# A change to a kernel

A Trainium2 kernel in raw Bass. Each change is traced through the code before it is run; then its result is given, and at the end why.

## The inputs

From the reference program:

~~~python
kernel_name = 'mk_prb_d4_jaxref_r8_c8f0d7'
~~~

The reference program's inputs, by name, type and shape:

~~~text
L0_attn_hidden_states: float32 [4, 1024, 256]
L0_attn_w_qkv: float32 [768, 256]
L0_attn_b_qkv: float32 [768]
L0_ffn_Wsh_up: float32 [2, 256, 128]
L0_ffn_Wsh_down: float32 [2, 128, 256]
L0_ffn_Wrt_up: float32 [16, 256, 128]
L0_ffn_Wrt_down: float32 [16, 128, 256]
L0_ffn_W_router: float32 [256, 16]
L1_attn_wq: float32 [256, 256]
L1_attn_wk: float32 [256, 256]
L1_attn_wv: float32 [256, 256]
L1_attn_wo: float32 [256, 256]
L1_attn_lq1: float32 [32]
L1_attn_lk1: float32 [32]
L1_attn_lq2: float32 [32]
L1_attn_lk2: float32 [32]
L1_ffn_gate_cp: float32 [2033]
L1_ffn_up_cp: float32 [2033]
L1_ffn_down_cp: float32 [2033]
L2_attn_norm1_w: float32 [256]
L2_attn_norm1_b: float32 [256]
L2_attn_norm2_w: float32 [256]
L2_attn_norm2_b: float32 [256]
L2_attn_time_decay: float32 [256]
L2_attn_time_faaaa: float32 [256]
L2_attn_Wr: float32 [256, 256]
L2_attn_Wk: float32 [256, 256]
L2_attn_Wv: float32 [256, 256]
L2_attn_Wo: float32 [256, 256]
L2_attn_time_mix_r: float32 [1, 1, 256]
L2_attn_time_mix_k: float32 [1, 1, 256]
L2_attn_time_mix_v: float32 [1, 1, 256]
L2_attn_Wcr: float32 [256, 256]
L2_attn_Wck: float32 [256, 768]
L2_attn_Wcv: float32 [768, 256]
L2_attn_cm_mix: float32 [1, 1, 256]
L2_ffn_w_gate_up: float32 [2048, 256]
L2_ffn_w_proj: float32 [256, 1024]
L3_attn_w_qkv: float32 [768, 256]
L3_attn_b_qkv: float32 [768]
L3_attn_w_out: float32 [256, 256]
L3_attn_b_out: float32 [256]
L3_ffn_gate_w: float32 [8, 256]
L3_ffn_w_up: float32 [704, 256]
L3_ffn_w_gate: float32 [704, 256]
L3_ffn_w_down: float32 [256, 704]
L3_ffn_up_A: float32 [8, 16, 256]
L3_ffn_up_B: float32 [8, 704, 16]
L3_ffn_gate_A: float32 [8, 16, 256]
L3_ffn_gate_B: float32 [8, 704, 16]
L3_ffn_down_A: float32 [8, 16, 704]
L3_ffn_down_B: float32 [8, 256, 16]
~~~

## The kernel

This version passes the check below. Parts that the changes do not touch are left out, as marked.

~~~python
import concourse.bass as bass
from concourse import mybir
from contextlib import ExitStack, contextmanager
import numpy as np
F32 = mybir.dt.float32
F16 = mybir.dt.float16
BF16 = mybir.dt.bfloat16
F32R = mybir.dt.float32r
U32 = mybir.dt.uint32
ALU = mybir.AluOpType
ACT = mybir.ActivationFunctionType
AX = mybir.AxisListType
RMAX = bass.bass_isa.ReduceOp.max
RADD = bass.bass_isa.ReduceOp.add
B, S, D = 4, 1024, 256
P = 128
H = P // 2
NT = S // P
KD = D // P
CH = 512
NC = S // CH
TC = CH // P
HD = 16
NM = 16
LN_EPS = 1e-5
RMS_EPS = 1.1920929e-07
# ... lines 27 to 31 left out
F1 = 1024
F2 = 768
# ... lines 34 to 38 left out
ARENA = 49584
# ... lines 40 to 45 left out
class Memory:
    pass
# ... lines 48 to 50 left out
        sems = [ctx.enter_context(nc.semaphore(n)) for n in names]
# ... lines 52 to 56 left out
class Steps:
    def __init__(self, engine, sem):
        self.engine, self.sem, self.count = engine, sem, 0
    def __call__(self, instruction):
        self.count += 1
        instruction.then_inc(self.sem, 1)
        self.engine.wait_ge(self.sem, self.count)
# ... lines 64 to 68 left out
def tiles_of(dram):
    return dram.rearrange("b (t p) n -> p (b t) n", p=P)
def fetch_next(sp, m, src, batch):
    sp.sem_clear(m.x_in)
    for chunk_stored in m.stored:
        sp.sem_clear(chunk_stored)
    sp.dma_start(m.x[:, :, :], tiles_of(src)[:, bass.ds(batch * NT + NT, NT), :]).then_inc(m.x_in, 16)
# ... lines 76 to 83 left out
    def __init__(self, tensor, start=0):
        self.tensor, self.at = tensor, start
# ... lines 86 to 94 left out
def setup_constants(nc, m, f, io):
    with stage(nc, "cleared", "selected", "psum_cleared", "tables_in", "zeroed", pool=True) as \
            (block, cleared, selected, psum_cleared, tables_in, zeroed):
        @block.gpsimd
        def _(pool):
# ... lines 100 to 118 left out
            def place(out, compare, fill, base, pattern, channel_multiplier=1):
                nonlocal n
                pool.affine_select(out=out, in_=out, compare_op=compare, fill=fill, base=base, pattern=pattern,
                                   channel_multiplier=channel_multiplier).then_inc(selected, 1)
                n += 1
                pool.wait_ge(selected, n)
# ... lines 125 to 141 left out
        def _(dve):
            dve.memset(m.ps[:, :, :], 0.0).then_inc(psum_cleared, 1)
            dve.wait_ge(selected, 1)
            dve.tensor_copy(m.ident_h[:, :], m.ident[:, :])
            dve.tensor_copy(m.ident_b[:, :], m.ident[:, :])
        @block.sync
        def _(sp):
            sp.dma_start(m.x[:, :, :], rows(io.x[0])).then_inc(m.x_in, 16)
            for c in range(NC):
                sp.dma_start(m.sums[B, c * CH:(c + 1) * CH, :], io.x[B, c * CH:(c + 1) * CH, :]).then_inc(m.stored[c], 16)
# ... lines 152 to 160 left out
def load_weights(nc, m, early, early_in, late=(), late_in=None, fetch=None):
    with stage(nc) as (block,):
        @block.sync
        def _(sp):
            for i in range(0, len(early), 2):
                sp.dma_start(*early[i]).then_inc(early_in[i] if isinstance(early_in, list) else early_in, 16)
            if fetch is not None:
                sp.wait_ge(m.x_in, 16)
                sp.sem_clear(m.x_in)
                sp.dma_start(m.x[:, :, :], rows(fetch[0])).then_inc(m.x_in, 16)
            for dst, src in late[0::2]:
                sp.dma_start(dst, src).then_inc(late_in, 16)
        @block.scalar
        def _(act):
            for i in range(1, len(early), 2):
                act.dma_start(*early[i]).then_inc(early_in[i] if isinstance(early_in, list) else early_in, 16)
            for dst, src in late[1::2]:
# ... lines 178 to 199 stand in the diff
        for t in range(NT):
            dve.wait_ge(self.stats, t + 1)
            dve.bn_aggr(self.var[:, t, :], self.st[:, t, :]).then_inc(self.std_in, 1)
        dve.wait_ge(self.std_in, NT)
        dve.tensor_scalar(self.veps, self.var[:, :, 1], LN_EPS, None, ALU.add).then_inc(self.std_in, 1)
        dve.wait_ge(self.std_done, 1)
        dve.reciprocal(self.rstd, self.std).then_inc(self.rstd_in, 1)
        dve.wait_ge(self.rstd_in, 1)
        for t in range(NT):
            dve.tensor_scalar(self.dst[:, t, :], src[:, t, :], self.var[:, t, 0:1], self.rstd[:, t:t + 1],
                              ALU.subtract, ALU.mult).then_inc(self.normed, 1)
        if self.bias is not None:
            dve.wait_ge(self.normed, NT)
            dve.wait_ge(*weights)
            dve.tensor_tensor(src[:, :, :], src[:, :, :], self.bias[:, :].unsqueeze(1).broadcast_to([P, NT, D]), ALU.add)
    def tensor(self, pe):
        for t in range(NT):
            pe.wait_ge(self.normed, t + 1)
            for k in range(KD):
                at = (2 * k + t % 2) * P
# ... lines 220 to 222 left out
    def scalar(self, act):
        m = self.m
        if self.fetched:
            act.wait_ge(m.x_in, 16)
            for t in range(0, NT, 2):
                if t % TC == 0:
                    act.wait_ge(m.stored[t // TC], 16)
                act.activation(self.src[:, t:t + 2, :], m.x[:, t:t + 2, :], ACT.Copy).then_inc(self.src_in, 1)
        act.wait_ge(self.std_in, NT + 1)
        act.activation(self.std, self.veps, ACT.Sqrt).then_inc(self.std_done, 1)
        for i in range(NT // 2):
            act.wait_ge(self.turned, 2 * (i + 1))
            cols = slice(2 * i * P, 2 * (i + 1) * P)
            pair = m.ps[:, self.bank + i, :].rearrange("p (k n) -> p k n", k=KD)
            if self.scale_w is None:
                act.activation(self.dst_t[:, :, cols], pair, ACT.Identity).then_inc(self.stored, 1)
            else:
                for k in range(KD):
# ... lines 241 to 280 stand in the diff
    lag = 2 + behind
    def sums(t):
        return m.small[:, (t % 2) * gh:(t % 2 + 1) * gh]
    def roots(t):
        return m.small[:, (2 + t % 2) * gh:(3 + t % 2) * gh]
    half = HD // 2
# ... lines 287 to 293 left out
    n_norm = len(Normalisation.SEMAPHORES)
    with stage(nc, *names, *Normalisation.SEMAPHORES, *(Routing.SEMAPHORES if routed is not None else ()), pool=True) as \
            (block, proj, taken, steps, pool_done, rotated, hi, stacked, turned, stored,
             cleared, rms_in, rms_std, squared, *norm_sems):
        routing = Routing(m, routed, w_router, norm_sems[n_norm:]) if routed is not None else None
        norm_sems = norm_sems[:n_norm]
        norm = Normalisation(m, m.acc, a.xn, m.xn_t, norm_sems, fetched=True, bias=out_bias)
# ... lines 301 to 303 left out
        def _(pe):
            def turn(t):
                pe.wait_ge(stacked, 2 * (t + 1))
                if t >= 2:
                    pe.wait_ge(stored, t - 1)
# ... lines 309 to 316 left out
            for t in range(NT):
                if t >= 2:
                    pe.wait_ge(taken, 2 * (t - 1))
                pe.wait_ge(norm.stored, t // 2 + 1)
                if t == 2:
                    pe.wait_ge(norm.stored, NT // 2)
# ... lines 323 to 355 left out
            def mean_squares(t):
                ss = sums(t)
                dve.wait_ge(squared, t + 1)
                step(dve.tensor_reduce(ss, a.t1[:, t % 2, :].rearrange("p (h c) -> p h c", c=HD), AX.X, ALU.add))
                dve.tensor_scalar(ss, ss, 1.0 / HD, RMS_EPS, ALU.mult, ALU.add).then_inc(rms_in, 1)
# ... lines 361 to 444 left out
    SEMAPHORES = ("score_pair_in", "score_pair_out", "max_steps", "max_split", "max_rows_set_0", "max_rows_set_1")
# ... lines 446 to 449 left out
        self.items, self.done = [], {}
# ... lines 451 to 479 left out
        before = [i for i in range(n) if self.banks[i] == self.banks[n]]
# ... lines 481 to 488 left out
        _, g, j, qt, c = self.items[n]
        w = min(CH, (qt + 1) * P - c * CH)
        diag = qt // TC == c
        pair = g * self.maps // 2 + j
# ... lines 493 to 503 left out
    def step(self, dve, instruction):
        self.step_count += 1
        instruction.then_inc(self.steps, 1)
        dve.wait_ge(self.steps, self.step_count)
# ... lines 508 to 525 left out
        _, g, j, qt, c = self.items[n]
# ... lines 527 to 550 left out
def attention(nc, m, a, maps, width, wout, out_scale, batch, fetch=None, store=None, routed=None):
# ... lines 552 to 576 left out
    with stage(nc, "scored", "exped", "masked", "summed", "evac", "turned", "steps", "given", "y_turned", "y_stored",
# ... lines 578 to 592 left out
        def _(sp):
            if fetch is not None:
                fetch_next(sp, m, fetch, batch)
            if store is not None:
                store_sums(sp, m, store, batch, added)
# ... lines 598 to 650 left out
            def project(t):
                pe.wait_ge(y_stored, t + 1)
                for k in range(KD):
                    last = pe.matmul(m.ps[:, project_bank(t), D:2 * D], a.yt[:, t % 2, k * P:(k + 1) * P], wout[:, k, :],
                                     start=(k == 0), stop=(k == KD - 1))
                last.then_inc(projected, 1)
# ... lines 657 to 691 left out
        def _(dve):
# ... lines 693 to 703 left out
            def give(t, half):
# ... lines 705 to 722 left out
                else:
                    vd = 2 * HD
                    pair = sums.rearrange("p (h s) c -> p h s c", s=2)
# ... lines 726 to 770 left out
def attention_memory(m, ar, heads, vd, groups, ring):
# ... lines 772 to 791 left out
    a.t2 = pre.take(2, 512)
    a.qs = pre.take(2, NM * 64, dtype=F16)
    a.ks = pre.take(2, NM * 64, dtype=F16)
    a.scratch_end, a.end = pre.at, ar.at
    pre = Arena(ar.tensor, key_place)
    a.xn = pre.take(NT, D)
# ... lines 798 to 803 stand in the diff
    f.inter = ar.take(3, CH)
    f.gate = ar.take(2, CH)
    ar = Arena(parts)
    f.x = ar.take(2, KD, S, dtype=F32R)
    f.h = ar.take(2, 2, F1 // P, CH, dtype=F32R)
    return f
def gated_ffn(nc, m, f, wg, wu, wd, rms, batch, store):
    ni = F1 // P
    units = NC * ni
    with stage(nc, "x_high", "x_low", "upped", "silued", "gated", "high", "low", "square_even", "square_odd", "summed",
# ... lines 814 to 816 left out
        ms, root, inv = (m.small[:, i * NT:(i + 1) * NT] for i in range(3))
        def sums(c):
# ... lines 819 to 823 left out
        def _(sp):
            store_sums(sp, m, store, batch, added)
        @block.tensor
        def _(pe):
            def up(n):
                c, i = divmod(n, ni)
                if n >= 3:
                    pe.wait_ge(gated, n - 2)
                if i == 0:
                    pe.wait_ge(x_low, KD * (c + 1))
                for j, w in enumerate((wg, wu)):
                    terms = [(k, q) for k in range(KD) for q in products]
# ... lines 836 to 839 left out
                    last.then_inc(upped, 1)
            def sum_squares(c):
                pe.wait_ge(summed, (ni - 1) * (c + 1))
# ... lines 843 to 845 left out
                last.then_inc(sumsq, 1)
            def down(c):
                pe.wait_ge(low, ni * (c + 1))
                if rms and c < NC - 1:
                    sum_squares(c)
                for j in range(TC):
                    if rms and c == NC - 1 and j == 2:
                        pe.wait_ge(gated, units)
# ... lines 854 to 860 left out
                    terms = [(i, q) for i in range(ni) for q in products]
# ... lines 862 to 873 left out
        def _(act):
            def split_x(c):
                for k in range(KD):
                    act.activation(f.x[:, 0, k, c * CH:(c + 1) * CH], m.xn_t[:, k, c * CH:(c + 1) * CH],
                                   ACT.Copy).then_inc(x_high, 1)
            def split(n):
                c, i = divmod(n, ni)
                act.wait_ge(gated, n + 1)
                act.activation(f.h[:, 0, c % 2, i, :], f.inter[:, n % 3, :], ACT.Copy).then_inc(high, 1)
            def roots(c):
                act.wait_ge(ms_in, c + 1)
                act.activation(root[:, c * TC:(c + 1) * TC], ms[:, c * TC:(c + 1) * TC], ACT.Sqrt).then_inc(rms_done, 1)
# ... lines 886 to 903 left out
            def split_x(c):
                for k in range(KD):
                    dve.wait_ge(x_high, KD * c + k + 1)
                    cols = slice(c * CH, (c + 1) * CH)
                    dve.tensor_tensor(f.x[:, 1, k, cols], m.xn_t[:, k, cols], f.x[:, 0, k, cols].bitcast(F32),
                                      ALU.subtract).then_inc(x_low, 1)
            def split(n):
                c, i = divmod(n, ni)
                dve.wait_ge(high, n + 1)
                dve.tensor_tensor(f.h[:, 1, c % 2, i, :], f.inter[:, n % 3, :], f.h[:, 0, c % 2, i, :].bitcast(F32),
                                  ALU.subtract).then_inc(low, 1)
            def mean_squares(c):
                cols = slice(c * TC, (c + 1) * TC)
                dve.wait_ge(sumsq, c + 1)
                dve.tensor_scalar(ms[:, cols], sums(c), 1.0 / F1, RMS_EPS, ALU.mult, ALU.add).then_inc(ms_in, 1)
                dve.wait_ge(rms_done, c + 1)
                step(dve.reciprocal(inv[:, cols], root[:, cols]))
# ... lines 921 to 978 left out
    SEMAPHORES = ("logits", "route_steps", "shifted", "exped", "chosen", "ranked")
    PARTS = 5
    def __init__(self, m, f, w_router, sems):
        self.m, self.f, self.w_router = m, f, w_router
        self.logits, self.steps, self.shifted, self.exped, self.chosen, self.ranked = sems
# ... lines 984 to 992 left out
        self.bank = bank
# ... lines 994 to 1005 left out
    def scalar(self, act):
        act.wait_ge(self.shifted, 1)
        act.activation(self.f.prob[:, :, :], self.f.prob[:, :, :], ACT.Exp).then_inc(self.exped, 1)
    def vector(self, dve, part, bank=None):
# ... lines 1010 to 1018 left out
        step = self.step
# ... lines 1020 to 1080 left out
        rest = len(mp.items) - ahead
# ... lines 1082 to 1265 left out
        for n, (kind, t) in enumerate(tiles):
# ... lines 1267 to 1334 left out
        def _(pool):
            for i, (n, win, out) in enumerate(units):
                pool.wait_ge(stored, 2 * (i + 1))
                pool.tensor_tensor(out[1], f.whole[:, i % 2, :, :], out[0].bitcast(F32), ALU.subtract).then_inc(split, 1)
# ... lines 1339 to 1342 left out
        def _(sp):
            for i, src in enumerate((io.lq1, io.lk1, io.lq2, io.lk2)):
                sp.dma_start(f.lqk[:, i, :], src.partition_broadcast(P)).then_inc(lam_in, 16)
# ... lines 1346 to 1356 left out
        def _(act):
            act.wait_ge(dots, 1)
            act.activation(m.small[:, 2:4], m.small[:, 0:2], ACT.Exp).then_inc(exped, 1)
def ternary_weights(nc, m, f, wgu, wp, parts_in, parts_done):
    parts = f.raw.shape[1]
    ng = f.raw.shape[2] // GROUP
    with stage(nc, "steps", "ready", "turned", "stored") as (block, steps, ready, turned, stored):
        @block.vector
        def _(dve):
# ... lines 1366 to 1368 left out
            for i in range(parts):
# ... lines 1370 to 1383 left out
                dve.sem_inc(ready, 1)
# ... lines 1385 to 1399 left out
        def _(pe):
            for u in range(len(outs)):
                pe.wait_ge(ready, part_of[u] + 1)
                if u >= 4:
                    pe.wait_ge(stored, u - 3)
# ... lines 1405 to 1409 left out
        def _(act):
            for u in range(len(outs)):
                act.wait_ge(turned, u + 1)
                act.activation(outs[u], m.ps[:, u % 4, :].bitcast(BF16)[:, 0:4 * P].rearrange("p (i n) -> p i n", n=P),
                               ACT.Copy).then_inc(stored, 1)
# ... lines 1415 to 1417 left out
        def _(dve):
            dve.wait_ge(*weights)
            dve.tensor_scalar(w.omix[:, :, :], w.mix[:, :, :], -1.0, 1.0, ALU.mult, ALU.add)
        @block.scalar
        def _(act):
            act.wait_ge(*weights)
            act.activation(w.decay[:, :], w.td[:, :], ACT.Exp).then_inc(steps, 1)
            act.wait_ge(steps, 1)
            act.activation(w.decay[:, :], w.decay[:, :], ACT.Exp, scale=-1.0)
            act.activation(w.bonus[:, :], w.tf[:, :], ACT.Exp)
def mixed_with_last(dve, step, out, h_t, mix, omix, j):
    for k in range(KD):
        step(dve.tensor_scalar(out[:, k, :], h_t[:, k, 0:S], omix[:, j, k:k + 1], None, ALU.mult))
        ins = dve.scalar_tensor_tensor(out[:, k, :], h_t[:, k, 1:S + 1], mix[:, j, k:k + 1], out[:, k, :],
                                       ALU.mult, ALU.add)
# ... lines 1433 to 1486 stand in the diff
                step(dve.tensor_tensor_scan(f.st[:, k, :], w.decay[:, k:k + 1].broadcast_to([P, S]), f.kk[:, k, :],
# ... lines 1488 to 1556 stand in the diff
            (block, logits, kept, steps, maxes, maxes_all, shifted, exped, sums, sums_all, spread, turned):
        tw = f.tw[:, :, :]
        by_slot = tw.rearrange("p t r -> p r t")
        @block.tensor
        def _(pe):
            for t in range(NT):
# ... lines 1563 to 1577 left out
        def _(act):
            act.wait_ge(shifted, 1)
            act.activation(tw, tw, ACT.Exp).then_inc(exped, 1)
            for n in range(8):
                r, kind, c = n // 4, n // 2 % 2, n % 2
                act.wait_ge(turned, n + 1)
                dst = (f.oh, f.wb)[kind]
                act.activation(dst[:, r, c * CH:(c + 1) * CH], m.ps[:, n, :], ACT.Copy)
        @block.gpsimd
        def _(pool):
            pool.wait_ge(maxes, 1)
            pool.partition_all_reduce(f.red_all[:, 0:2], f.red[:, 0:2], P, RMAX).then_inc(maxes_all, 1)
            pool.wait_ge(sums, 1)
            pool.partition_all_reduce(f.red_all[:, 2:4], f.red[:, 2:4], P, RADD).then_inc(sums_all, 1)
        @block.vector
        def _(dve):
# ... lines 1594 to 1599 left out
            dve.wait_ge(steps, step.count)
# ... lines 1601 to 1605 left out
            dve.wait_ge(steps, step.count)
# ... lines 1607 to 1662 left out
                        mp.tensor_share(pe, ("first", n))
# ... lines 1664 to 1698 left out
                        mp.tensor_share(pe, ("down", q))
# ... lines 1700 to 1707 left out
                mp.tensor_share(pe, ("second", n))
# ... lines 1709 to 1717 left out
        def _(act):
            def silu(n, r):
                act.wait_ge((firsts, seconds)[r], n + 1)
                if n >= 1:
                    act.wait_ge(gated, 2 * (n - 1) + r + 1)
                act.activation(f.s[:, r, :], part(n, 0), ACT.Silu).then_inc(silued, 1)
            for n in range(units):
                silu(n, 0)
                silu(n, 1)
# ... lines 1727 to 1793 left out
        def _(sp):
            fetch_next(sp, m, fetch, batch)
            mp.sync_rows(sp)
def program(nc, io, out):
    with ExitStack() as ctx:
        def sb(name, shape, dt=F32):
            return ctx.enter_context(nc.sbuf_tensor(name, shape, dt))
        m = Memory()
        m.ps = ctx.enter_context(nc.psum_tensor("ps", [P, 8, CH], F32))
        m.x = sb("x_next", [P, NT, D])
        m.sums = nc.dram_tensor("sums", (B + 1, S, D), F32, kind="Internal").ap()
        m.x_in = ctx.enter_context(nc.semaphore("next_in"))
        m.stored = [ctx.enter_context(nc.semaphore(f"sums_stored_{c}")) for c in range(NC)]
# ... lines 1807 to 1812 left out
        m.ones_col = sb("ones_col", [P, 1])
# ... lines 1814 to 1818 left out
        m.small = sb("small", [P, 8 * NM])
        m.norm = sb("norm", [P, 2, 11 * NT])
# ... lines 1821 to 1832 left out
        def place(name, words, dt=F32):
            with nc.sbuf_tensor(name, [P, words], dt) as tensor:
                yield tensor
# ... lines 1836 to 1840 left out
        with place("arena0", ARENA) as arena:
# ... lines 1842 to 1857 left out
            xn = ar.take(NT, D)
# ... lines 1859 to 1888 left out
        fixed, split = 2 * NT * D + 3 * KD * D + KD * D + 4 * NM * HD, 6 * KD * F1
        rest = ARENA - fixed - split
        with place("arena1", fixed) as arena, place("weight_parts1", split, F32R) as parts:
# ... lines 1892 to 1896 left out
            wg = [ar.take(KD, F1, dtype=F32R) for _ in range(2)]
            wu = [ar.take(KD, F1, dtype=F32R) for _ in range(2)]
            wd = [ar.take(F1 // P, D, dtype=F32R) for _ in range(2)]
# ... lines 1900 to 1904 left out
            with place("making1", rest) as making:
# ... lines 1906 to 1914 left out
                spline_weights(nc, m, f, io, wg, wu, wd)
                lambda_scalar(nc, m, f, io)
            with nc.Fori(0, B) as b:
                with place("attention1", rest) as data:
                    a = attention_memory(m, Arena(data), NM // 2, 2 * HD, NM // 2, 6)
                    attention_operands(nc, m, a, None, wqkv, None, turn, True, NM // 2, 2 * HD, (early_in, early_done))
# ... lines 1921 to 1927 stand in the diff
            w = Memory()
            w.wr, w.wk, w.wv, w.wo, w.wcr = (ar.take(KD, D) for _ in range(5))
            w.wck = ar.take(KD, F2)
            w.wcv = ar.take(F2 // P, D)
            w.mix = ar.take(4, KD)
            w.omix = ar.take(4, KD)
            w.td, w.tf, w.decay, w.bonus, w.n1w, w.n1b, w.n2w, w.n2b = (ar.take(KD) for _ in range(8))
            ar = Arena(parts)
            wgu = ar.take(KD, 2 * F1, dtype=F32R)
            wp = ar.take(F1 // P, D, dtype=F32R)
# ... lines 1938 to 1943 left out
            with place("making2", rest) as making:
                part = 8 * D
# ... lines 1946 to 1952 left out
                f.sc = ar.take(part // GROUP, dtype=BF16)
                early = [(f.raw[:, i, h * part // 2:(h + 1) * part // 2].rearrange("p (t n) -> p t n", n=D),
                          rows(io.w_gate_up[8 * P * i + 4 * P * h:8 * P * i + 4 * P * (h + 1), :]))
                         for i in range(2) for h in range(2)]
                early += [(f.raw[:, 2, h * F1:(h + 1) * F1], io.w_proj[h * P:(h + 1) * P, :]) for h in range(2)]
                load_weights(nc, m, early, [raw_in[i] for i in range(3) for h in range(2)], late, late_in, fetch=m.sums)
# ... lines 1959 to 1988 stand in the diff
            bqkv = ar.take(3 * D)
            wo = ar.take(KD, D)
            bo = ar.take(D)
            w = Memory()
            w.up = ar.take(KD, M3 * P)
            w.gate = ar.take(KD, M3 * P)
# ... lines 1995 to 2022 left out
            at = ar.at
# ... lines 2024 to 2040 left out
            def _(sp):
                for chunk_stored in m.stored:
                    sp.wait_ge(chunk_stored, 16)
def rotation_tables(sign, n):
    inv = 1.0 / 10000.0 ** (np.arange(0, HD, 2, dtype=np.float32) / HD)
# ... lines 2046 to 2049 left out
def spline_grid(n_ctrl):
# ... lines 2051 to 2055 left out
    parts = [0.5 * (-f + 2 * f ** 2 - f ** 3), 0.5 * (2 - 5 * f ** 2 + 3 * f ** 3),
# ... lines 2057 to 2069 left out
    order = np.concatenate([(h + j * HD).ravel() for j in range(3)])
# ... lines 2071 to 2096 left out
    order = np.concatenate([qk, np.arange(2 * D, 3 * D)])
# ... lines 2098 to 2127 left out
~~~

## The check

Each version is built for the chip and then run in the instruction-level simulator with its race detector on. The run must end, and the outputs must be finite and agree with the reference within bounds. A version can fail by a data race, a semaphore race, a deadlock, NaN or inf, wrong values, a read of memory that it has not written, or a refusal by the build. The simulator fills memory that was never written with NaN and refuses most reads of bytes that still belong to an earlier tile.

## Change 1, to the kernel above

~~~diff
--- before.py
+++ after.py
@@ -178,22 +178,23 @@
                 act.dma_start(dst, src).then_inc(late_in, 16)
 class Normalisation:
     SEMAPHORES = ("src_in", "stats", "std_in", "std_done", "rstd_in", "normed", "tile_turned", "pair_stored")
-    def __init__(self, m, src, dst, dst_t, sems, fetched=False, bias=None, scale_w=None, scale_b=None, after=None):
+    def __init__(self, m, src, dst, dst_t, sems, fetched=False, bias=None, scale_w=None, scale_b=None, ready=None,
+                 place=0):
         self.m, self.src, self.dst, self.dst_t, self.fetched, self.bias = m, src, dst, dst_t, fetched, bias
         self.scale_w, self.scale_b = scale_w, scale_b
-        self.after = after
-        self.bank = 4 if after is None else 0
+        self.ready = ready
+        self.bank = 4
         (self.src_in, self.stats, self.std_in, self.std_done, self.rstd_in, self.normed, self.turned,
          self.stored) = sems
-        small = m.norm[:, 0 if after is None else 1, :]
+        small = m.norm[:, place, :]
         self.var = small[:, 0:2 * NT].rearrange("p (t c) -> p t c", c=2)
         self.st = small[:, 2 * NT:8 * NT].rearrange("p (t c) -> p t c", c=6)
         self.std, self.rstd, self.veps = (small[:, i * NT:(i + 1) * NT] for i in range(8, 11))
     def vector(self, dve, weights=None):
         src = self.src
         for t in range(NT):
-            if self.after is not None:
-                dve.wait_ge(self.after.normed, t + 1)
+            if self.ready is not None:
+                dve.wait_ge(self.ready, t + 1)
             if self.fetched and t % 2 == 0:
                 dve.wait_ge(self.src_in, t // 2 + 1)
             dve.bn_stats(self.st[:, t, :], src[:, t, :]).then_inc(self.stats, 1)
@@ -241,40 +242,6 @@
                     last = act.activation(self.dst_t[:, k, cols], pair[:, k, :], ACT.Identity,
                                           bias=self.scale_b[:, k:k + 1], scale=self.scale_w[:, k:k + 1])
                 last.then_inc(self.stored, 1)
-def normalise(nc, m, src, dst, dst_t, **options):
-    with stage(nc, *Normalisation.SEMAPHORES) as (block, *sems):
-        norm = Normalisation(m, src, dst, dst_t, sems, **options)
-        @block.vector
-        def _(dve):
-            norm.vector(dve)
-        @block.tensor
-        def _(pe):
-            norm.tensor(pe)
-        @block.scalar
-        def _(act):
-            norm.scalar(act)
-def normalise_twice(nc, m, f, scale_w, scale_b):
-    n = len(Normalisation.SEMAPHORES)
-    seconds = [f"second_{name}" for name in Normalisation.SEMAPHORES]
-    with stage(nc, *Normalisation.SEMAPHORES, *seconds, pool=True) as (block, *sems):
-        first = Normalisation(m, m.acc, f.xn, m.xn_t, sems[:n], fetched=True)
-        second = Normalisation(m, f.xn, f.n, f.h_t[:, :, 1:S + 1], sems[n:], scale_w=scale_w, scale_b=scale_b,
-                               after=first)
-        @block.vector
-        def _(dve):
-            first.vector(dve)
-            second.vector(dve)
-        @block.tensor
-        def _(pe):
-            first.tensor(pe)
-            second.tensor(pe)
-        @block.scalar
-        def _(act):
-            first.scalar(act)
-            second.scalar(act)
-        @block.gpsimd
-        def _(pool):
-            pool.memset(f.h_t[:, :, 0:1], 0.0)
 def attention_operands(nc, m, a, out_bias, wqkv, bias, table, rms, heads, vd, weights, routed=None, w_router=None):
     gh = 2 * NM
     behind = 1 if rms else 0
@@ -798,6 +765,7 @@
     return a
 GATED_WORDS = 5 * CH
 FFN_PARTS = 2 * KD * S + 4 * F1 // P * CH
+MIXING_PARTS = 2 * KD * S + 2 * F1 // P * CH
 def gated_memory(data, parts):
     f = Memory()
     ar = Arena(data)
@@ -1433,54 +1401,296 @@
         if k == 0:
             step(ins)
     return ins
-def time_mix(nc, m, f, w, batch, fetch):
-    order = (("k", w.wk, 1), ("v", w.wv, 2), ("r", w.wr, 0))
-    with stage(nc, "mixed", "steps", "proj", "k_kept", "kv_made", "r_kept", "wkv", "outed", "added", "summed") as \
-            (block, mixed, steps, proj, k_kept, kv_made, r_kept, wkv, outed, added, summed):
+def mixing_layer(nc, m, f, w, wg, wu, wd, batch, sums):
+    ni, nf = F1 // P, F2 // P
+    norm_names = Normalisation.SEMAPHORES
+    n_norm = len(norm_names)
+    with stage(nc, "mixed", "steps", "proj", "k_kept", "kv_made", "r_kept", "wkv", "outed", "summed", "rest_added",
+               "gate_in", "gated", "upped", "squared", "downed", "scaled", "mix_added",
+               "x_high", "x_low", "pair_in", "silued", "joined", "high", "low", "square", "square_summed", "ffn_downed",
+               "ffn_added", "sumsq", "ms_in", "rms_done", "first_column", *[f"{n}_{i}" for i in range(3) for n in norm_names], pool=True) as \
+            (block, mixed, steps, proj, k_kept, kv_made, r_kept, wkv, outed, summed, rest_added,
+             gate_in, gated, upped, squared, downed, scaled, mix_added,
+             x_high, x_low, pair_in, silued, joined, high, low, square, square_summed, ffn_downed,
+             ffn_added, sumsq, ms_in, rms_done, first_column, *norm_sems):
+        n_sems = [norm_sems[i * n_norm:(i + 1) * n_norm] for i in range(3)]
+        first = Normalisation(m, m.acc, f.xn, m.xn_t, n_sems[0], fetched=True)
+        second = Normalisation(m, f.xn, f.n, f.h_t[:, :, 1:S + 1], n_sems[1], scale_w=w.n1w, scale_b=w.n1b,
+                               ready=first.normed, place=1)
+        third = Normalisation(m, f.xn, f.n, f.h_t[:, :, 1:S + 1], n_sems[2], scale_w=w.n2w, scale_b=w.n2b,
+                              ready=summed)
+        ms, root, inv = (m.small[:, i * NT:(i + 1) * NT] for i in range(3))
+        order = (("k", w.wk, 1), ("v", w.wv, 2), ("r", w.wr, 0))
+        def turn_of(kind, n):
+            return {"up": n + 2 * (n // ni), "squares": 8 + 10 * n, "down": 9 + 10 * n}[kind]
+        def pair(kind, n):
+            return 2 * (turn_of(kind, n) % 2)
+        def chunk(c):
+            return slice(c * CH, (c + 1) * CH)
         @block.sync
         def _(sp):
-            fetch_next(sp, m, fetch, batch)
+            sp.wait_ge(first.src_in, NT // 2)
+            fetch_next(sp, m, sums, batch)
+            for t, (done, count) in ((0, (mix_added, TC)), (TC, (ffn_added, NT))):
+                sp.wait_ge(done, count)
+                sp.dma_start(tiles_of(sums)[:, bass.ds(batch * NT + t, TC), :], m.acc[:, t:t + TC, :]
+                             ).then_inc(m.stored[t // TC], 16)
         @block.tensor
         def _(pe):
-            for n, (name, wt, j) in enumerate(order):
+            def pair_free(kind, n):
+                before = turn_of(kind, n) - 2
+                if before < 0:
+                    return
+                c, i = divmod(before, ni + 2)
+                if i < ni:
+                    pe.wait_ge(joined, c * ni + i + 1)
+                elif i == ni:
+                    pe.wait_ge(ms_in, c + 1)
+                else:
+                    pe.wait_ge(ffn_added, TC * (c + 1))
+            def ffn_up(n):
+                c, i = divmod(n, ni)
+                pair_free("up", n)
+                if i == 0:
+                    pe.wait_ge(x_low, KD * (c + 1))
+                for j, wt in enumerate((wg, wu)):
+                    terms = [(k, q) for k in range(KD) for q in range(2)]
+                    for k, q in terms:
+                        last = pe.matmul(m.ps[:, pair("up", n) + j, :], wt[:, k, i * P:(i + 1) * P],
+                                         f.x[:, q, k, chunk(c)], start=(k, q) == terms[0], stop=(k, q) == terms[-1])
+                last.then_inc(pair_in, 1)
+            def ffn_squares(c):
+                pair_free("squares", c)
+                pe.wait_ge(square_summed, (ni - 1) * (c + 1))
+                for j in range(TC):
+                    last = pe.matmul(m.ps[:, pair("squares", c), j:j + 1], f.acc[:, c, j * P:(j + 1) * P],
+                                     m.ones_col[:, 0:1], start=True, stop=True)
+                last.then_inc(sumsq, 1)
+            def ffn_down(c):
+                pair_free("down", c)
+                pe.wait_ge(low, ni * (c + 1))
+                for j in range(TC):
+                    terms = [(i, q) for i in range(ni) for q in range(2)]
+                    for i, q in terms:
+                        last = pe.matmul(m.ps[:, pair("down", c) + j // 2, (j % 2) * D:(j % 2 + 1) * D],
+                                         f.h[:, q, i, j * P:(j + 1) * P], wd[:, i, :],
+                                         start=(i, q) == terms[0], stop=(i, q) == terms[-1])
+                last.then_inc(ffn_downed, 1)
+            def project(n):
+                name, wt, j = order[n]
                 pe.wait_ge(mixed, n + 1)
                 for o in range(KD):
                     for c in range(NC):
                         u = 4 * n + 2 * o + c
-                        if u >= 8:
-                            pe.wait_ge(k_kept, u - 8 + 1)
+                        if n == 1:
+                            pe.wait_ge(k_kept, u - 3)
+                        if n == 2:
+                            pe.wait_ge(kv_made, u - 7)
                         for k in range(KD):
-                            last = pe.matmul(m.ps[:, u % 8, :], wt[:, k, o * P:(o + 1) * P],
-                                             f.mix[:, j, k, c * CH:(c + 1) * CH], start=(k == 0), stop=(k == KD - 1))
+                            last = pe.matmul(m.ps[:, 4 + u % 4, :], wt[:, k, o * P:(o + 1) * P],
+                                             f.mix[:, j, k, chunk(c)], start=(k == 0), stop=(k == KD - 1))
                         last.then_inc(proj, 1)
-            for t in range(NT):
+            def out(t):
                 pe.wait_ge(wkv, KD)
-                if t < 4:
-                    pe.wait_ge(kv_made, 4)
-                else:
+                if t >= 4:
                     pe.wait_ge(summed, t - 3)
                 for k in range(KD):
                     last = pe.matmul(m.ps[:, 4 + t % 4, 0:D], f.st[:, k, t * P:(t + 1) * P], w.wo[:, k, :],
                                      start=(k == 0), stop=(k == KD - 1))
                 last.then_inc(outed, 1)
+            def mix_gate(t):
+                pe.wait_ge(mixed, 4)
+                if t >= 4:
+                    pe.wait_ge(gated, t - 3)
+                for k in range(KD):
+                    last = pe.matmul(m.ps[:, 4 + t % 4, 0:D], f.mix[:, 0, k, t * P:(t + 1) * P], w.wcr[:, k, :],
+                                     start=(k == 0), stop=(k == KD - 1))
+                last.then_inc(gate_in, 1)
+            def mix_up(n):
+                c, i = divmod(n, nf)
+                if n < 4:
+                    pe.wait_ge(gated, n + 5)
+                else:
+                    pe.wait_ge(squared, n - 3)
+                for k in range(KD):
+                    last = pe.matmul(m.ps[:, 4 + n % 4, :], w.wck[:, k, i * P:(i + 1) * P], f.mix[:, 0, k, chunk(c)],
+                                     start=(k == 0), stop=(k == KD - 1))
+                last.then_inc(upped, 1)
+            def mix_down(t):
+                c, j = divmod(t, TC)
+                if t < 4:
+                    pe.wait_ge(squared, 2 * nf - 3 + t)
+                else:
+                    pe.wait_ge(scaled, t - 3)
+                for i in range(nf):
+                    last = pe.matmul(m.ps[:, 4 + t % 4, 0:D], f.kc[:, c, i, j * P:(j + 1) * P], w.wcv[:, i, :],
+                                     start=(i == 0), stop=(i == nf - 1))
+                last.then_inc(downed, 1)
+            first.tensor(pe)
+            ffn_up(0)
+            ffn_up(1)
+            pe.wait_ge(first.stored, NT // 2)
+            second.tensor(pe)
+            ffn_up(2)
+            ffn_up(3)
+            project(0)
+            ffn_up(4)
+            project(1)
+            ffn_up(5)
+            project(2)
+            ffn_up(6)
+            ffn_up(7)
+            for t in range(NT):
+                out(t)
+            ffn_squares(0)
+            ffn_down(0)
+            third.tensor(pe)
+            ffn_up(8)
+            ffn_up(9)
+            for t in range(NT):
+                mix_gate(t)
+            ffn_up(10)
+            for n in range(2 * nf):
+                mix_up(n)
+                if n % 4 == 3:
+                    ffn_up(11 + n // 4)
+            for t in range(NT):
+                mix_down(t)
+                if t in (1, 3):
+                    ffn_up(14 + t // 2)
+            ffn_squares(1)
+            ffn_down(1)
         @block.scalar
         def _(act):
+            def split_x(c):
+                for k in range(KD):
+                    act.activation(f.x[:, 0, k, chunk(c)], m.xn_t[:, k, chunk(c)], ACT.Copy).then_inc(x_high, 1)
+            def silu(n):
+                act.wait_ge(pair_in, n + 1)
+                if n >= 2:
+                    act.wait_ge(joined, n - 1)
+                act.activation(f.gate[:, n % 2, :], m.ps[:, pair("up", n), :], ACT.Silu).then_inc(silued, 1)
+            def split(n):
+                c, i = divmod(n, ni)
+                act.wait_ge(joined, n + 1)
+                if c >= 1:
+                    act.wait_ge(ffn_downed, c)
+                act.activation(f.h[:, 0, i, :], f.inter[:, n % 3, :], ACT.Copy).then_inc(high, 1)
+                if i >= 3:
+                    act.wait_ge(square_summed, (ni - 1) * c + i - 2)
+                if i == 0 and c >= 1:
+                    act.wait_ge(square_summed, (ni - 1) * c)
+                act.activation(f.acc[:, c, :] if i == 0 else f.sq[:, i % 2, :], f.inter[:, n % 3, :],
+                               ACT.Square).then_inc(square, 1)
+            def roots(c):
+                act.wait_ge(ms_in, c + 1)
+                act.activation(root[:, c * TC:(c + 1) * TC], ms[:, c * TC:(c + 1) * TC], ACT.Sqrt).then_inc(rms_done, 1)
+            def keep_k(u):
+                act.wait_ge(proj, u + 1)
+                act.activation(f.kk[:, u // 2, chunk(u % 2)], m.ps[:, 4 + u, :], ACT.Copy).then_inc(k_kept, 1)
+            def keep_r(u):
+                act.wait_ge(proj, 8 + u + 1)
+                act.activation(f.rs[:, u // 2, chunk(u % 2)], m.ps[:, 4 + u, :], ACT.Sigmoid).then_inc(r_kept, 1)
+            def mix_square(n):
+                act.wait_ge(upped, n + 1)
+                act.activation(f.kc[:, n // nf, n % nf, :], m.ps[:, 4 + n % 4, :], ACT.Square).then_inc(squared, 1)
+            first.scalar(act)
+            split_x(0)
+            second.scalar(act)
+            silu(0)
+            silu(1)
+            split_x(1)
+            split(0)
+            split(1)
             for u in range(4):
-                act.wait_ge(proj, u + 1)
-                act.activation(f.kk[:, u // 2, (u % 2) * CH:(u % 2 + 1) * CH], m.ps[:, u, :], ACT.Copy).then_inc(k_kept, 1)
+                keep_k(u)
+            silu(2)
+            silu(3)
+            split(2)
+            split(3)
+            silu(4)
+            split(4)
+            silu(5)
             for u in range(4):
-                act.wait_ge(proj, 8 + u + 1)
-                act.activation(f.rs[:, u // 2, (u % 2) * CH:(u % 2 + 1) * CH], m.ps[:, u, :],
-                               ACT.Sigmoid).then_inc(r_kept, 1)
+                keep_r(u)
+            split(5)
+            silu(6)
+            split(6)
+            silu(7)
+            split(7)
+            third.scalar(act)
+            roots(0)
+            for t in range(NT):
+                act.wait_ge(gate_in, t + 1)
+                act.activation(f.sg[:, t, :], m.ps[:, 4 + t % 4, 0:D], ACT.Sigmoid).then_inc(gated, 1)
+            silu(8)
+            silu(9)
+            split(8)
+            split(9)
+            silu(10)
+            split(10)
+            for n in range(2 * nf):
+                mix_square(n)
+                if n % 4 == 3:
+                    silu(11 + n // 4)
+                    split(11 + n // 4)
+            for i in (14, 15):
+                silu(i)
+                split(i)
+            roots(1)
         @block.vector
         def _(dve):
             step = Steps(dve, steps)
-            for name, wt, j in order:
-                mixed_with_last(dve, step, f.mix[:, j, :, :], f.h_t, w.mix, w.omix, j).then_inc(mixed, 1)
+            def mix(n):
+                j = order[n][2] if n < 3 else 3
+                mixed_with_last(dve, step, f.mix[:, j % 3, :, :], f.h_t, w.mix, w.omix, j).then_inc(mixed, 1)
+            def join(n):
+                dve.wait_ge(silued, n + 1)
+                if n >= 3:
+                    dve.wait_ge(low, n - 2)
+                    dve.wait_ge(square, n - 2)
+                dve.tensor_tensor(f.inter[:, n % 3, :], f.gate[:, n % 2, :], m.ps[:, pair("up", n) + 1, :],
+                                  ALU.mult).then_inc(joined, 1)
+            def mean_squares(c):
+                cols = slice(c * TC, (c + 1) * TC)
+                dve.wait_ge(sumsq, c + 1)
+                dve.tensor_scalar(ms[:, cols], m.ps[:, pair("squares", c), 0:TC], 1.0 / F1, RMS_EPS, ALU.mult,
+                                  ALU.add).then_inc(ms_in, 1)
+                dve.wait_ge(rms_done, c + 1)
+                step(dve.reciprocal(inv[:, cols], root[:, cols]))
+            def ffn_add(c):
+                dve.wait_ge(ffn_downed, c + 1)
+                for j in range(TC):
+                    t = c * TC + j
+                    dve.wait_ge(*((rest_added, t + 1) if c == 0 else (mix_added, t + 1)))
+                    dve.scalar_tensor_tensor(m.acc[:, t, :], m.ps[:, pair("down", c) + j // 2, (j % 2) * D:(j % 2 + 1) * D],
+                                             inv[:, t:t + 1], m.acc[:, t, :], ALU.mult, ALU.add).then_inc(ffn_added, 1)
+            def mix_add(t):
+                dve.wait_ge(downed, t + 1)
+                if t >= 2:
+                    dve.wait_ge(mix_added, t - 1)
+                tmp = f.tmp[:, t % 2, :]
+                dve.tensor_tensor(tmp, f.sg[:, t, :], m.ps[:, 4 + t % 4, 0:D], ALU.mult).then_inc(scaled, 1)
+                dve.wait_ge(scaled, t + 1)
+                if t < TC:
+                    dve.wait_ge(ffn_added, t + 1)
+                dve.tensor_tensor(m.acc[:, t, :], m.acc[:, t, :], tmp, ALU.add).then_inc(mix_added, 1)
+            first.vector(dve)
+            second.vector(dve)
+            join(0)
+            dve.wait_ge(second.stored, NT // 2)
+            dve.wait_ge(first_column, 1)
+            mix(0)
+            join(1)
+            mix(1)
+            join(2)
+            mix(2)
+            join(3)
+            join(4)
             for u in range(4):
                 dve.wait_ge(proj, 4 + u + 1)
                 dve.wait_ge(k_kept, u + 1)
-                part = f.kk[:, u // 2, (u % 2) * CH:(u % 2 + 1) * CH]
+                part = f.kk[:, u // 2, chunk(u % 2)]
                 dve.tensor_tensor(part, part, m.ps[:, 4 + u, :], ALU.mult).then_inc(kv_made, 1)
             dve.wait_ge(kv_made, 4)
             for k in range(KD):
@@ -1488,69 +1698,49 @@
                                             0.0, ALU.mult, ALU.add))
                 step(dve.scalar_tensor_tensor(f.st[:, k, 0:1], f.kk[:, k, 0:1], w.bonus[:, k:k + 1], f.st[:, k, 0:1],
                                               ALU.mult, ALU.add))
+                join(5 + k)
+            for k in range(KD):
                 dve.wait_ge(r_kept, 2 * (k + 1))
                 dve.tensor_tensor(f.st[:, k, :], f.st[:, k, :], f.rs[:, k, :], ALU.mult).then_inc(wkv, 1)
+            join(7)
             for t in range(NT):
                 dve.wait_ge(outed, t + 1)
                 dve.tensor_tensor(f.xn[:, t, :], f.xn[:, t, :], m.ps[:, 4 + t % 4, 0:D], ALU.add).then_inc(summed, 1)
-                dve.wait_ge(summed, t + 1)
-                dve.tensor_tensor(m.acc[:, t, :], m.acc[:, t, :], f.xn[:, t, :], ALU.add)
-def channel_mix(nc, m, f, w):
-    nf = F2 // P
-    with stage(nc, "mixed", "steps", "upped", "squared", "gate_in", "gated", "downed", "scaled", "added") as \
-            (block, mixed, steps, upped, squared, gate_in, gated, downed, scaled, added):
-        @block.tensor
-        def _(pe):
-            def down(c):
-                for j in range(TC):
-                    t = c * TC + j
-                    if t >= 2:
-                        pe.wait_ge(gated, t - 1)
-                    for k in range(KD):
-                        last = pe.matmul(m.ps[:, 4 + t % 2, 0:D], f.mix[:, 0, k, t * P:(t + 1) * P], w.wcr[:, k, :],
-                                         start=(k == 0), stop=(k == KD - 1))
-                    last.then_inc(gate_in, 1)
-                    pe.wait_ge(squared, nf * (c + 1))
-                    if t >= 2:
-                        pe.wait_ge(scaled, t - 1)
-                    for i in range(nf):
-                        last = pe.matmul(m.ps[:, 6 + t % 2, 0:D], f.kc[:, c, i, j * P:(j + 1) * P], w.wcv[:, i, :],
-                                         start=(i == 0), stop=(i == nf - 1))
-                    last.then_inc(downed, 1)
-            pe.wait_ge(mixed, 1)
-            for c in range(NC):
-                for i in range(nf):
-                    n = c * nf + i
-                    if n >= 4:
-                        pe.wait_ge(squared, n - 3)
-                    for k in range(KD):
-                        last = pe.matmul(m.ps[:, n % 4, :], w.wck[:, k, i * P:(i + 1) * P],
-                                         f.mix[:, 0, k, c * CH:(c + 1) * CH], start=(k == 0), stop=(k == KD - 1))
-                    last.then_inc(upped, 1)
-            for c in range(NC):
-                down(c)
-        @block.scalar
-        def _(act):
-            for n in range(NC * nf):
-                act.wait_ge(upped, n + 1)
-                act.activation(f.kc[:, n // nf, n % nf, :], m.ps[:, n % 4, :], ACT.Square).then_inc(squared, 1)
+            third.vector(dve)
             for t in range(NT):
-                act.wait_ge(gate_in, t + 1)
-                if t >= 2:
-                    act.wait_ge(scaled, t - 1)
-                act.activation(f.sg[:, t % 2, :], m.ps[:, 4 + t % 2, 0:D], ACT.Sigmoid).then_inc(gated, 1)
-        @block.vector
-        def _(dve):
-            step = Steps(dve, steps)
-            mixed_with_last(dve, step, f.mix[:, 0, :, :], f.h_t, w.mix, w.omix, 3).then_inc(mixed, 1)
+                dve.tensor_tensor(m.acc[:, t, :], m.acc[:, t, :], f.xn[:, t, :], ALU.add).then_inc(rest_added, 1)
+            mean_squares(0)
+            ffn_add(0)
+            dve.wait_ge(third.stored, NT // 2)
+            mix(3)
+            for n in range(8, 14):
+                join(n)
             for t in range(NT):
-                dve.wait_ge(gated, t + 1)
-                dve.wait_ge(downed, t + 1)
-                if t >= 1:
-                    dve.wait_ge(added, t)
-                dve.tensor_tensor(f.tmp[:, :], f.sg[:, t % 2, :], m.ps[:, 6 + t % 2, 0:D], ALU.mult).then_inc(scaled, 1)
-                dve.wait_ge(scaled, t + 1)
-                dve.tensor_tensor(m.acc[:, t, :], m.acc[:, t, :], f.tmp[:, :], ALU.add).then_inc(added, 1)
+                mix_add(t)
+                if t in (1, 3):
+                    join(14 + t // 2)
+            mean_squares(1)
+            ffn_add(1)
+        @block.gpsimd
+        def _(pool):
+            def split_x(c):
+                for k in range(KD):
+                    pool.wait_ge(x_high, KD * c + k + 1)
+                    pool.tensor_tensor(f.x[:, 1, k, chunk(c)], m.xn_t[:, k, chunk(c)], f.x[:, 0, k, chunk(c)].bitcast(F32),
+                                       ALU.subtract).then_inc(x_low, 1)
+            pool.memset(f.h_t[:, :, 0:1], 0.0).then_inc(first_column, 1)
+            for n in range(2 * ni):
+                c, i = divmod(n, ni)
+                if i == 0:
+                    split_x(c)
+                pool.wait_ge(high, n + 1)
+                pool.tensor_tensor(f.h[:, 1, i, :], f.inter[:, n % 3, :], f.h[:, 0, i, :].bitcast(F32),
+                                   ALU.subtract).then_inc(low, 1)
+                if i >= 1:
+                    pool.wait_ge(square, n + 1)
+                    if i >= 2:
+                        pool.wait_ge(square_summed, (ni - 1) * c + i - 1)
+                    pool.tensor_tensor(f.acc[:, c, :], f.acc[:, c, :], f.sq[:, i % 2, :], ALU.add).then_inc(square_summed, 1)
 def route_pairs(nc, m, f, w_gate):
     with stage(nc, "logits", "kept", "steps", "maxes", "maxes_all", "shifted", "exped", "sums", "sums_all",
                "spread", "turned", pool=True) as \
@@ -1921,7 +2111,7 @@
                     attention(nc, m, a, 2, 64, wo, 1.0 - LAMBDA_INIT, b, fetch=m.sums)
                 with place("ffn1", rest - FFN_PARTS) as data, place("ffn_parts1", FFN_PARTS, F32R) as parts:
                     gated_ffn(nc, m, gated_memory(data, parts), wg, wu, wd, False, b, m.sums)
-        fixed, split = 12000, 3 * KD * F1
+        fixed, split = 9760, 3 * KD * F1
         rest = ARENA - fixed - split
         with place("arena2", fixed) as arena, place("weights2", split, F32R) as parts:
             ar = start(arena)
@@ -1959,30 +2149,30 @@
                 late_done += 16 * len(late)
                 ternary_weights(nc, m, f, wgu, wp, raw_in, 32)
             time_mix_scalars(nc, m, w, (late_in, late_done))
-            with nc.Fori(0, B) as b:
-                with place("mixes2", rest) as data:
-                    f = Memory()
-                    ar = Arena(data)
-                    f.xn = ar.take(NT, D)
-                    f.n = ar.take(NT, D)
-                    f.h_t = ar.take(KD, S + 1)
-                    f.mix = ar.take(3, KD, S)
-                    f.rs = ar.take(KD, S)
-                    f.kk = ar.take(KD, S)
-                    f.st = ar.take(KD, S)
-                    f.kc = Arena(data, 2 * NT * D + KD * (S + 1) + KD * S).take(NC, F2 // P, CH)
-                    f.sg = Arena(data).take(2, D)
-                    f.tmp = Arena(data, 2 * D).take(D)
-                    normalise_twice(nc, m, f, w.n1w, w.n1b)
-                    time_mix(nc, m, f, w, b, m.sums)
-                    normalise(nc, m, f.xn, f.n, f.h_t[:, :, 1:S + 1], scale_w=w.n2w, scale_b=w.n2b)
-                    channel_mix(nc, m, f, w)
-                with place("ffn2", rest - FFN_PARTS) as data, place("ffn_parts2", FFN_PARTS, F32R) as parts:
-                    f = gated_memory(data, parts)
-                    ar = Arena(data, GATED_WORDS)
-                    f.acc = ar.take(NC, CH)
-                    f.sq = ar.take(2, CH)
-                    gated_ffn(nc, m, f, [wgu[:, :, 0:F1]], [wgu[:, :, F1:2 * F1]], [wp], True, b, m.sums)
+            with place("mixes2", rest - MIXING_PARTS) as data, place("ffn_parts2", MIXING_PARTS, F32R) as parts:
+                f = Memory()
+                ar = Arena(data)
+                f.xn = ar.take(NT, D)
+                n_place = ar.at
+                f.n = ar.take(NT, D)
+                f.h_t = ar.take(KD, S + 1)
+                f.mix = ar.take(3, KD, S)
+                f.rs = ar.take(KD, S)
+                st_place = ar.at
+                f.st = ar.take(KD, S)
+                f.inter = ar.take(3, CH)
+                f.gate = ar.take(2, CH)
+                f.acc = ar.take(NC, CH)
+                f.sq = ar.take(2, CH)
+                f.kk = Arena(data, n_place).take(KD, S)
+                f.sg = Arena(data, n_place).take(NT, D)
+                f.kc = Arena(data, st_place - 3 * KD * S).take(NC, F2 // P, CH)
+                f.tmp = Arena(data, st_place).take(2, D)
+                ar = Arena(parts)
+                f.x = ar.take(2, KD, S, dtype=F32R)
+                f.h = ar.take(2, F1 // P, CH, dtype=F32R)
+                with nc.Fori(0, B) as b:
+                    mixing_layer(nc, m, f, w, wgu[:, :, 0:F1], wgu[:, :, F1:2 * F1], wp, b, m.sums)
         with place("arena3", ARENA) as arena:
             ar = start(arena)
             wqkv = ar.take(KD, 3 * D)
~~~

### Trace

1. Hunks in order.
   - `Normalisation`: `after` becomes `ready` and `place`; the bank is always 4; the `m.norm` half is chosen by `place`.
   - `normalise` and `normalise_twice` go, with the stage boundaries behind them.
   - `MIXING_PARTS` is added.
   - `time_mix` and `channel_mix` become one stage, `mixing_layer`, which also holds the FFN. FFN work uses banks 0-3; mixing and all three normalisations use banks 4-7.
   - `fixed` becomes 9760. `mixes2` and `ffn_parts2` get a new layout, with `kk`, `sg`, `kc` and `tmp` as aliases.

2. Space. `split` = 3·2·1024 = 6144 words, so `rest` = 49584 − 9760 − 6144 = 33680. `MIXING_PARTS` = 4096 + 8192 = 12288, which leaves 21392 for data. The takes are 2048 + 2048 + 2050 + 6144 + 2048 + 2048 + 1536 + 1024 + 1024 + 1024 = 20994 words, 1592 bytes below the 21392. Arena2 holds 5·512 + 1536 + 1536 + 8 + 8 + 16 = 5664 words. The arena1 formula counts `2 * NT * D` = 4096 for the shared tiles, and 5664 + 4096 = 9760. Both fit.

3. Aliases. `kc` starts at `st_place - 3 * KD * S`, that is at `mix[1]`, and has 6144 words, so it covers `mix[1]`, `mix[2]` and `rs`. `mix(3)` writes `f.mix[:, 0]`, which is outside it. `kc` is first written after `mixed` = 4, long past the `rs` reads. `kk` lies on `f.n`: `keep_k` follows `second.turned`, so PE has read `n`. The scans that read `kk` are waited by `step` before `third.vector` rewrites `n`. `sg` follows `gate_in`, hence `third.stored`. `tmp` on `st` follows the PE reads counted by `outed`. These hold.

4. Banks 4-7. `project(0)` waits `mixed` 1, which needs `second.stored` 4. u=4..7 wait `k_kept` 1..4, and u=8..11 wait `kv_made` 1..4. `out(0)` waits `wkv` 2, hence `r_kept` 4; `out(4)` waits `summed` 1. `third.tensor` follows `summed` 8 through `normed`. `mix_gate(4)` waits `gated` 1. `mix_up(0)` waits `gated` 5, the gate that used bank 4. `mix_up(4)` waits `squared` 1. `mix_down(0)` waits `squared` 9, which is n=8, again bank 4. No bank is reused early.

5. Banks 0-3. up 0..7 have turns 0..7, squares(0) 8, down(0) 9, up 8..15 turns 10..17, then 18 and 19. `up(2)` looks at turn 0 and waits `joined` 1. `squares(0)` looks at turn 6: `joined` 7. `down(0)`: `joined` 8. `up(8)` looks at turn 8: `ms_in` 1. `up(9)`: `ffn_added` 4. `up(10)` looks at turn 10: `joined` 9. `squares(1)` looks at turn 16: `joined` 15. A `joined` increment follows `silued`, so both banks of the pair have been read.

6. Can the queues block each other? Early: ACT `second.scalar` needs PE `second.tensor`, which sits behind `up(0)`; that needs `x_low` 2 from Pool, fed by ACT `split_x(0)`, issued earlier. Middle: DVE `join(4)` needs `silu(4)`, which needs `up(4)` and so `joined` 3. `join(6)` needs `silu(6)` after `keep_r`; `project(2)` needs `kv_made` 4, issued before. Third: `roots(0)` stands behind `third.scalar`, whose PE part follows `down(0)`; that needs only `low` 8. Late: `up(14)` needs `joined` 13; `up(15)` needs `joined` 14 while `join(14)` follows `mix_add(1)`, fed by `mix_down(1)`. No cycle appears.

7. Small FFN buffers. `split(3)` waits `square_summed` 1 before reusing `sq[1]`. `join(3)` waits `low` 1 and `square` 1 before `inter[0]`. Chunk 1 of `f.h` waits `ffn_downed` 1. Pool waits on its own `square_summed` before each later add of the same chunk. All are ordered.

8. SP waits `first.src_in` 4 before `fetch_next` clears `x_in` and `stored`. ACT has passed every wait on them by then, since its t=4 copy follows the wait on `m.stored[1]`. The clears are ordered, and the stores wait `mix_added` 4 (itself behind `ffn_added`) and `ffn_added` 8.

9. Now the removed boundary between `xn_t`'s writer and its reader. Formerly `split_x` ran in `gated_ffn`, a later stage. Now ACT runs `first.scalar(act)` then `split_x(0)` at once. The first ends with `act.activation(self.dst_t[:, :, cols], pair, ACT.Identity).then_inc(self.stored, 1)` for i=0..3, with `dst_t` = `m.xn_t`. The second reads `m.xn_t[:, k, chunk(0)]`, columns 0:512, written by i=0 and i=1. Which wait orders them?

10. ACT's last waits before `split_x(0)` are on `self.turned` 2, 4, 6 and 8. PE raises these from the `normed` tiles, and each pair i uses its own bank 4+i, so the printed lines give PE no need of `stored` there; the body of `tensor` (lines 220-222) is left out. The explicit `pe.wait_ge(first.stored, NT // 2)` comes after `up(1)`, and `up(0)` itself waits `x_low`, fed by this very `split_x(0)`. So nothing carries completion of i=0 and i=1 back to ACT. `split_x` has no `wait_ge` in its body, and `scalar` has none on `self.stored`.

11. Does one queue suffice? The Trainium skill's VectorE page says a same-engine read after write is not made safe by the pipeline drain, and reports a stale ScalarE accumulator output used by the next op. It also says one intervening DVE op removed the stale read; here i=2 and i=3 intervene, so silicon may well read good bytes. That is an observation about timing, not a semaphore. The kernel's own text waits in such places: `act.wait_ge(steps, 1)` between the two Exp on `w.decay`, and `dve.wait_ge(self.normed, NT)` before overwriting `src`. A detector working on semaphores finds no order here.

12. Is `split_x(1)` alike? It follows `second.scalar`, which waits on `second.turned`; PE raised that after `first.stored` 4. That one is ordered transitively. Other own-engine reads are covered too: DVE `second` waits `first.normed`, `ffn_add` waits `rest_added` or `mix_added`, `mix_add` waits `scaled`, and the `rest_added` reads of `xn` follow `third`'s wait on `summed`. The reads of `sg` follow `gated` 8 through PE. The gap at `split_x(0)` stands alone.

13. Weighing: space, aliases, banks, queue order and clears close. The one open access is ACT's read of `m.xn_t` chunk 0 behind its own unwaited writes, present on every iteration. The forecast is a data race, with the remaining doubt being whether the detector takes ACT's queue as order.

Verdict before the run: it fails with a data race (chance of passing: 24 in 100).

### Result

The version failed with a data race.

~~~text
RaceCondition: Single-core race (core 0)
READ(arena2) without proper synchronization with prior op WRITE(arena2) which is Activation instruction #1537, but this READ is only synchronized with Activation instructions through #1536.
Prior Instruction I-8422 : ACT Activation wait:S[tile_turned_0]>=2 out=[dt.float32@arena2_set+2048:[[9760, 128], [1024, 2], [1, 256]]] in=[dt.float32@ps_set+2048:[[4096, 128], [1, 512]], 0, 1, 0] func=ActivationFunctionType.Identity  update:S[pair_stored_0]++1
Current Instruction I-8429 : ACT Activation out=[dt.float32r@ffn_parts2_set:[[12288, 128], [1, 512]]] in=[dt.float32@arena2_set+2048:[[9760, 128], [1, 512]], 0, 1, 0] func=ActivationFunctionType.Copy  update:S[x_high]++1
~~~

## Trying a fix

Steps 9 to 11 found it: I-8422 (Activation #1537, waiting `tile_turned_0` >= 2) is the i=0 write of `m.xn_t`, and I-8429 is the first copy in `split_x(0)`, ordered only through #1536. ACT needs its own wait on `first.stored`.

~~~diff
--- before.py
+++ after.py
@@ -1596,4 +1596,5 @@
                 act.activation(f.kc[:, n // nf, n % nf, :], m.ps[:, 4 + n % 4, :], ACT.Square).then_inc(squared, 1)
             first.scalar(act)
+            act.wait_ge(first.stored, NT // 2)
             split_x(0)
             second.scalar(act)
~~~

The count 4 covers all four pair writes, so both copies of `split_x(0)` and, through `x_high`, Pool's reads are ordered. All four increments come from ACT instructions ahead of the wait and depend only on `first.tensor`, which stands before `up(0)`, so no cycle is added. No space changes. The remaining risk is a second race or a wrong value that the early stop hid in this large merged stage; the printed waits show none. Chance of passing: 84 in 100.

The patched version passed the check.

The pass confirms that ACT's missing wait was the fault and that no second race was hidden behind it; the patched version was not run on a chip. The patch cures it, with slightly more order than needed: chunk 0 needs only `first.stored` 2, and waiting for 4 also orders `split_x(0)` after pairs 2 and 3. The wait could equally stand in `split_x`, as 2 and then 4.

## Why change 1 failed

The rule that decides the case, from the message and from the Trainium skill on VectorE, is that a same-engine read after write, with no stage boundary between the two, needs a wait or an explicit drain. Before the change `split_x` ran in `gated_ffn`, a later stage than the writes of `m.xn_t`, and the stage boundary ordered the two.

On a chip the harm is unclear: the skill's ScalarE stale case is an accumulator output used as the next op's `scale`, and its removal by one intervening op is reported for DVE. Here pairs i=2 and i=3 intervene. Not run.

The trace in hindsight. Steps 9 and 10 decided it, and step 12's transitive order for `split_x(1)` holds, so the patched version needed no wait there. Step 6 has a slip, "that needs only `low` 8": `ffn_down(0)` also waits `joined` 8 through `pair_free`, as step 5 says, and `low` 8 implies it, so nothing changes. These numbers of steps 2, 4 and 5 recount: 20994 words, 1592 bytes, `squared` 9 and `joined` 15. Step 10 noted that part of `tensor` is left out. The result settles the doubt in step 13: the detector does not take ACT's queue as order.

To carry over. When stages are fused, list each engine's reads of data that the same engine wrote in the earlier stage, and find a semaphore wait that carries the completion of those writes back before the read.
